# A change to a kernel

A Trainium2 kernel in raw Bass. Each change is traced through the code before it is run; then its result is given, and at the end why.

## The inputs

From the reference program:

~~~python
kernel_name = 'mk_adj_preln_d4_adj_r2_c3cbf2'
~~~

The reference program's inputs, by name, type and shape:

~~~text
x: float32 [64, 128, 256]
adj: float32 [128, 128]
L0_gnn_Wq: float32 [256, 256]
L0_gnn_Wk: float32 [256, 256]
L0_gnn_Wv: float32 [256, 256]
L1_gnn_W: float32 [256, 256]
L1_gnn_a: float32 [512, 1]
L1_gnn_beta: float32 [1]
L2_gnn_weight: float32 [256, 256]
L2_gnn_bias: float32 [256]
L3_gnn_Wq: float32 [256, 256]
L3_gnn_bq: float32 [256]
L3_gnn_Wk: float32 [256, 256]
L3_gnn_bk: float32 [256]
L3_gnn_Wv: float32 [256, 256]
L3_gnn_bv: float32 [256]
L3_gnn_Wo: float32 [256, 256]
L3_gnn_bo: float32 [256]
~~~

## The kernel

This version passes the check below. Parts that the changes do not touch are left out, as marked.

~~~python
from contextlib import ExitStack
import numpy as np
import concourse.bass as bass
from concourse import mybir
F32 = mybir.dt.float32
F32R = mybir.dt.float32r
ALU = mybir.AluOpType
ACT = mybir.ActivationFunctionType
AX_X = mybir.AxisListType.X
def gnn_stack_kernel(nc, x, adj, w):
    GRAPHS, N, D = x.shape
    PAIRS = GRAPHS // 2
    C = D // 128
    HEADS = 8
    HD = D // HEADS
    R = 128 // HD
    EPS = 1e-5
    ALPHA = 0.2
    QSCALE = float(HD) ** -0.5
    out = w["out"]
    assert N == 128 and C == 2 and HD == 32 and GRAPHS % 2 == 0
    with ExitStack() as ctx:
        def sb(name, shape, dt=F32):
# ... lines 24 to 39 stand in the diff
        mbias = sb("mbias", [128, N])
        wq3 = [sb(f"wq3_{k}", [128, C, D], F32R) for k in range(2)]
        wk3 = [sb(f"wk3_{k}", [128, C, D], F32R) for k in range(2)]
        wv3 = [sb(f"wv3_{k}", [128, C, D], F32R) for k in range(2)]
        wo3 = [sb(f"wo3_{k}", [128, C, D], F32R) for k in range(2)]
# ... lines 45 to 48 left out
        mv = sb("mv", [128, 2, 2, 2])
        vare = sb("vare", [128, 2, 2])
        nmean = sb("nmean", [128, 2, 2])
        rstd = sb("rstd", [128, 2, 2])
        shift = sb("shift", [128, 2, 2])
        xn = sb("xn", [128, 2, D])
        xn2 = sb("xn2", [128, 2, D])
        hT = sb("hT", [128, C, 2, N])
# ... lines 57 to 64 stand in the diff
        rels = [sb(f"rels{k}", [128, 2, N], F32R) for k in range(2)]
        vals = [oTs[k][:, :, :, :].rearrange("p g c n -> p g (c n)") for k in range(2)]
        norm2 = sb("norm2", [128, 2])
        rnorm = sb("rnorm", [128, 2])
        wide = sb("wide", [128, R, 2 * C, N])
        prob = sb("prob", [128, R, 2 * C, N])
# ... lines 71 to 73 left out
        small = sb("small", [128, 64])
        adj_pair = adj_sb[:, :].unsqueeze(1).to_broadcast([128, 2, N])
        mbias_quad = mbias[:, :].unsqueeze(1).to_broadcast([128, 2 * C, N])
        xnb = [xn, xn2]
        def x_of(p, g):
            return xs[:, bass.ds(2 * p + g, 1), :].rearrange("p a d -> p (a d)")
        def x_pair(p):
            return xs[:, bass.ds(2 * p, 2), :]
        def since(n):
            return max(n, 0) if isinstance(n, int) else n
        def moments(dve, p, dve_step, b=0):
            for g in range(2):
                ins = nc.vector.bn_stats(stats[:, b, g, :], x_of(p, g))
            ins.then_inc(dve_step, 1)
        def mean_variance(dve, p, dve_step, b=0):
            dve.wait_ge(dve_step, 1)
            dve.wait_ge(dve_step, 2 * p + 1)
            for g in range(2):
                ins = nc.vector.bn_aggr(mv[:, b, g, :], stats[:, b, g, :])
# ... lines 93 to 100 stand in the diff
            root_argument(dve, p, dve_step, stats_ready, b)
        def inverse_root(pool, p, stats_ready, rstd_ready, b=0):
            pool.wait_ge(stats_ready, p + 1)
            nc.gpsimd.tensor_tensor(rstd[:, b, :], vare[:, b, :], mhalf[:, :], ALU.pow).then_inc(rstd_ready, 1)
        def root_and_shift(pool, p, stats_ready, rstd_ready, shift_ready, b=0):
            inverse_root(pool, p, stats_ready, rstd_ready, b)
            pool.wait_ge(rstd_ready, p + 1)
            nc.gpsimd.tensor_tensor(shift[:, b, :], nmean[:, b, :], rstd[:, b, :], ALU.mult).then_inc(shift_ready, 1)
        def transposes(pe_ps, src=xn):
            for c in range(C):
                for g in range(2):
                    ins = nc.tensor.transpose(pe_ps[:, c * 2 * N + g * N:c * 2 * N + (g + 1) * N],
                                              src[:, g, c * 128:(c + 1) * 128], ident[:, :])
            return ins
        hT_high = hTs[0][:, :, :, :].rearrange("p c g n -> p (c g n)")
        hT_low = hTs[1][:, :, :, :].rearrange("p c g n -> p (c g n)")
        hT_flat = hT[:, :, :, :].rearrange("p c g n -> p (c g n)")
        x_first, x_second, x_loaded = sem("l0_x_first"), sem("l0_x_second"), sem("l0_x_loaded")
        xn_ready, tr_done, hT_ready = sem("l0_xn_ready"), sem("l0_tr_done"), sem("l0_hT_ready")
# ... lines 120 to 123 left out
        stats_ready, rstd_ready = sem("l0_stats_ready"), sem("l0_rstd_ready")
        out_done, x_done, dstep = sem("l0_out_done"), sem("l0_x_done"), sem("l0_dve_step")
        l0_x_done = x_done
# ... lines 127 to 130 left out
        c_zeros, c_ident, c_ones, c_mhalf = sem("c_zeros"), sem("c_ident"), sem("c_ones"), sem("c_mhalf")
        m_done, turned, wa_done, adjT_done = sem("c_m_done"), sem("c_turned"), sem("c_wa_done"), sem("c_adjT_done")
        c_high, c_low = sem("c_high"), sem("c_low")
        w1T_ready, deg_step, deg_root, adjn_ready = sem("c_w1T_ready"), sem("c_deg_step"), sem("c_deg_root"), sem("c_adjn_ready")
        FIRST = 4
        HT, MM, WV, W1, WA, AT = bank[0], bank[7], bank[3], bank[4], bank[5], bank[6]
        raw = [sb(f"raw{k}", [128, C, D]) for k in range(5)]
        with ExitStack() as cctx:
            def tmp(name, shape):
                return cctx.enter_context(nc.sbuf_tensor(name, shape, F32))
# ... lines 141 to 148 left out
            with nc.Block() as block:
# ... lines 150 to 202 left out
                def _(dve):
# ... lines 204 to 227 left out
                    nc.vector.tensor_scalar(adjn[:, :], adj_sb[:, :], deg[:, 3:4], None, ALU.mult).then_inc(adjn_ready, 1)
# ... lines 229 to 232 left out
                    dve.wait_ge(rstd_ready, 2)
# ... lines 234 to 236 left out
                    ins.then_inc(xn_ready, 1)
                    layer_norm_stats(dve, 2, dstep, stats_ready)
                    dve.wait_ge(adjT_done, 1)
                    nc.vector.tensor_scalar(nadjT[:, :], AT[:, 0:N], deg[:, 3:4], None, ALU.mult)
                    dve.wait_ge(rows_loaded, 96)
# ... lines 242 to 251 stand in the diff
                    act.dma_start(xs[:, 0:2, :], x[0:2, :, :].rearrange("g n d -> n g d")).then_inc(x_first, 16)
                    act.dma_start(xs[:, 2:2 * FIRST, :], x[2:2 * FIRST, :, :].rearrange("g n d -> n g d")).then_inc(x_second, 16)
                    for k, name in enumerate(("L2_gnn_bias", "L3_gnn_bv", "L3_gnn_bo")):
                        act.dma_start(rows[:, k, :], w[name].rearrange("(o n) -> o n", o=1).to_broadcast([128, D])).then_inc(rows_loaded, 16)
                    act.dma_start(beta[:, :], w["L1_gnn_beta"].rearrange("(o n) -> o n", o=1).to_broadcast([128, 1])).then_inc(rows_loaded, 16)
# ... lines 257 to 260 left out
                    nc.scalar.copy(m_qk[0][:, :, :], as_chunks(MM)).then_inc(c_high, 1)
                    act.wait_ge(tr_done, 1)
                    nc.scalar.activation(hT_high, HT[:, :], ACT.Relu).then_inc(high_ready, 1)
# ... lines 264 to 267 left out
        l1_stats_ready, l1_rstd_ready, l1_shift_ready = sem("l1_stats_ready"), sem("l1_rstd_ready"), sem("l1_shift_ready")
        l1_xn_ready, l1_tr_done, l1_hT_ready, l1_step = sem("l1_xn_ready"), sem("l1_tr_done"), sem("l1_hT_ready"), sem("l1_dve_step")
        l2_stats_ready, l2_rstd_ready, l2_shift_ready = sem("l2_stats_ready"), sem("l2_rstd_ready"), sem("l2_shift_ready")
        l2_xn_ready, l2_yt_done, l2_step = sem("l2_xn_ready"), sem("l2_yt_done"), sem("l2_dve_step")
        l2_high_ready, l2_yt_ready = sem("l2_high_ready"), sem("l2_yt_ready")
        yT_high = [yTs[b][0][:, :, :, :].rearrange("p c g n -> p (c g n)") for b in range(2)]
        yT_low = [yTs[b][1][:, :, :, :].rearrange("p c g n -> p (c g n)") for b in range(2)]
        l3_stats_ready, l3_rstd_ready, l3_step = sem("l3_stats_ready"), sem("l3_rstd_ready"), sem("l3_dve_step")
        l3_xn_ready, l3_tr_done, l3_high_ready, l3_low_ready = sem("l3_xn_ready"), sem("l3_tr_done"), sem("l3_high_ready"), sem("l3_low_ready")
        def relu_norm(act, p, b, dst, shift_ready):
            act.wait_ge(shift_ready, p + 1)
            for g in range(2):
                ins = nc.scalar.activation(dst[:, g, :], x_of(p, g), ACT.Relu, bias=shift[:, b, g:g + 1],
                                           scale=rstd[:, b, g:g + 1])
            return ins
        def centre(pool, p, b, rstd_ready, xn_ready):
            pool.wait_ge(rstd_ready, p + 1)
            for g in range(2):
                ins = nc.gpsimd.tensor_scalar(xnb[b][:, g, :], xs[:, 2 * p + g, :], nmean[:, b, g:g + 1],
                                              rstd[:, b, g:g + 1], ALU.add, ALU.mult)
            ins.then_inc(xn_ready, 1)
        def gather_nodes(pe, ps, p, src, xn_ready):
            pe.wait_ge(xn_ready, p + 1)
            for c in range(C):
                for g in range(2):
                    ins = nc.tensor.matmul(ps[:, (2 * c + g) * N:(2 * c + g + 1) * N],
                                           src[:, g, c * 128:(c + 1) * 128], nadjT[:, :], start=True, stop=True)
            return ins
        def node_product(ps_g, weight, g):
            for c in range(C):
                ins = nc.tensor.matmul(ps_g, hT[:, c, g, :], weight[:, c, :], start=(c == 0), stop=(c == C - 1))
            return ins
# ... lines 300 to 313 left out
        HT, TT, VV, RR, NO, OO = bank[0:6]
        with nc.Block() as block:
# ... lines 316 to 324 left out
                def turn(p):
                    pe.wait_ge(xn_ready, p + 1)
                    pe.wait_ge(hT_ready, since(p))
                    transposes(HT).then_inc(tr_done, 1)
# ... lines 329 to 361 left out
                def step(p):
                    t_product(p)
                    turn(p + 1)
                    values(p)
                    relation(p)
                    outputs(p - 1)
# ... lines 368 to 380 left out
            def _(act):
# ... lines 382 to 400 left out
                for k, parts in enumerate((w2, wq3, wk3, wv3, wo3)):
                    act.wait_ge(raw_loaded[k], 16)
                    nc.scalar.copy(parts[0][:, :, :], raw[k][:, :, :]).then_inc(w_high, 1)
# ... lines 404 to 408 left out
                def step(p):
                    copy_t(p)
                    relu_high(p + 1)
                    relu_T(p + 1)
                    copy_v(p)
                    relation_high(p)
                with act.Fori(0, PAIRS // 2 - 1) as j:
# ... lines 416 to 429 stand in the diff
                    pool.wait_ge(relm_ready, p + 1)
                    pool.wait_ge(out_done, since(p))
                    nc.gpsimd.tensor_tensor(relsq[:, :, :], relm[:, :, :], relm[:, :, :], ALU.mult).then_inc(relsq_ready, 1)
                def relation_low(p):
                    pool.wait_ge(relm_high, p + 1)
                    nc.gpsimd.tensor_tensor(rels[1][:, :, :], relm[:, :, :], rels[0][:, :, :].bitcast(F32),
                                            ALU.subtract).then_inc(relm_low, 1)
# ... lines 437 to 442 left out
                def step(p):
                    squares(p)
                    inverse_norm(p - 1)
                    relation_low(p)
                    inverse_root(pool, p + 3, stats_ready, rstd_ready)
                with pool.Fori(0, PAIRS // 2 - 2) as j:
                    step(2 * j + 1)
                    step(2 * j + 2)
                for n, p in enumerate(range(PAIRS - 3, PAIRS)):
# ... lines 452 to 458 stand in the diff
                def statistics(p):
                    if not isinstance(p, int):
                        dve.wait_ge(x_loaded, 16 * (p - FIRST) + 16)
                    layer_norm_stats(dve, p, dstep, stats_ready)
                def normalise(p):
                    dve.wait_ge(rstd_ready, p + 1)
                    dve.wait_ge(tr_done, since(p))
                    for g in range(2):
                        ins = nc.vector.tensor_scalar(xn[:, g, :], x_of(p, g), mv[:, 0, g, 0:1], rstd[:, 0, g:g + 1],
                                                      ALU.subtract, ALU.mult)
                    ins.then_inc(xn_ready, 1)
# ... lines 470 to 473 left out
                def mask(p):
                    dve.wait_ge(rel_done, p + 1)
                    dve.wait_ge(relsq_ready, since(p))
                    dve.wait_ge(relm_low, since(p))
                    nc.vector.tensor_tensor(relm[:, :, :], RR[:, 0:2 * N].rearrange("p (g n) -> p g n", g=2),
                                            adj_pair, ALU.mult).then_inc(relm_ready, 1)
# ... lines 480 to 500 left out
                def step(p):
                    low_part(p + 1)
                    mask(p)
                    normalise(p + 2)
                    low_v(p)
                    copy_norm2(p - 1)
                    statistics(p + 3)
                    update(p - 1)
# ... lines 509 to 511 left out
                for n, p in enumerate(range(PAIRS - 3, PAIRS)):
# ... lines 513 to 519 left out
                    if n < 2:
                        layer_norm_stats(dve, n, l1_step, l1_stats_ready, n % 2)
                    update(p - 1)
                dve.wait_ge(l1_xn_ready, 1)
                layer_norm_stats(dve, 2, l1_step, l1_stats_ready)
                copy_norm2(PAIRS - 1)
# ... lines 526 to 773 stand in the diff
            l2_x_done = x_done
            stats_ready, rstd_ready, shift_ready = l2_stats_ready, l2_rstd_ready, l2_shift_ready
            high_ready = l2_high_ready
            YT, OO, TQ = bank[0:2], bank[2:4], bank[7]
            @block.tensor
            def _(pe):
                def gather(p, b):
                    pe.wait_ge(yt_ready, since(p - 1))
                    gather_nodes(pe, YT[b], p, xnb[b], xn_ready).then_inc(yt_done, 1)
                def outputs(p, b):
                    pe.wait_ge(yt_ready, p + 1)
                    pe.wait_ge(x_done, since(p - 1))
                    for g in range(2):
# ... lines 787 to 798 stand in the diff
                        outputs(4 * j + i - 1, (i + 1) % 2)
                pe.wait_ge(l3_xn_ready, 1)
                transposes(TQ).then_inc(l3_tr_done, 1)
                outputs(PAIRS - 1, 1)
            @block.scalar
            def _(act):
                def normalise(p, b):
                    act.wait_ge(yt_done, since(p - 1))
                    relu_norm(act, p, b, xnb[b], shift_ready).then_inc(xn_ready, 1)
                def copy_high(p, b):
                    act.wait_ge(yt_done, p + 1)
                    act.wait_ge(out_done, since(p - 1))
                    nc.scalar.copy(yT_high[b], YT[b][:, :]).then_inc(high_ready, 1)
# ... lines 812 to 819 left out
                nc.scalar.activation(hT_high, TQ[:, :], ACT.Relu).then_inc(l3_high_ready, 1)
            @block.gpsimd
            def _(pool):
                def add_bias(p):
                    pool.wait_ge(xn_ready, p + 1)
# ... lines 825 to 831 stand in the diff
                        root_and_shift(pool, 4 * j + i, stats_ready, rstd_ready, shift_ready, i % 2)
                        add_bias(4 * j + i - 2)
                inverse_root(pool, 0, l3_stats_ready, l3_rstd_ready)
# ... lines 835 to 840 left out
            def _(dve):
                def low_part(p, b):
                    dve.wait_ge(high_ready, p + 1)
                    nc.vector.tensor_tensor(yT_low[b], YT[b][:, :], yT_high[b].bitcast(F32), ALU.subtract).then_inc(yt_ready, 1)
                def update(p, b):
                    dve.wait_ge(out_done, p + 1)
                    dve.wait_ge(bias_done, p + 1)
                    nc.vector.tensor_tensor(x_pair(p), OO[b][:, :].rearrange("p (g d) -> p g d", g=2), x_pair(p),
                                            ALU.add).then_inc(x_done, 1)
                def step(p, b, first=False, norms=True):
                    if norms:
                        dve.wait_ge(xn_ready, p + 2)
                        moments(dve, p + 3, dstep, 1 - b)
                    if not first:
                        low_part(p, b)
                    if norms:
                        mean_variance(dve, p + 3, dstep, 1 - b)
                    if not first:
# ... lines 859 to 865 stand in the diff
                step(3, 1)
                with dve.Fori(1, PAIRS // 4 - 1) as j:
                    for i in range(4):
                        step(4 * j + i, i % 2)
                for p in range(PAIRS - 4, PAIRS):
                    step(p, p % 2, norms=p + 3 < PAIRS)
                    if p == PAIRS - 3:
                        dve.wait_ge(xn_ready, PAIRS - 1)
# ... lines 874 to 882 left out
                nc.vector.scalar_tensor_tensor(hT_low, TQ[:, :], 0.0, hT_high.bitcast(F32), ALU.max,
                                               ALU.subtract).then_inc(l3_low_ready, 1)
# ... lines 885 to 887 left out
            xn_ready, tr_done, dstep = l3_xn_ready, l3_tr_done, l3_step
            q_done, q_ready, k_done, k_ready = sem("l3_q_done"), sem("l3_q_ready"), sem("l3_k_done"), sem("l3_k_ready")
            v_done, v_ready, s_done, s_masked = sem("l3_v_done"), sem("l3_v_ready"), sem("l3_s_done"), sem("l3_s_masked")
            high_ready, low_ready, o_high_ready = l3_high_ready, l3_low_ready, sem("l3_o_high_ready")
            nmax_ready, exp_done, rinv_ready = sem("l3_nmax_ready"), sem("l3_exp_done"), sem("l3_rinv_ready")
            prob_ready, pt_done, pt_ready = sem("l3_prob_ready"), sem("l3_pt_done"), sem("l3_pt_ready")
            o_done, o_ready, y_done, x_done = sem("l3_o_done"), sem("l3_o_ready"), sem("l3_y_done"), sem("l3_x_done")
            stats_ready, rstd_ready = l3_stats_ready, l3_rstd_ready
            bias_done, stored = sem("l3_bias_done"), sem("l3_stored")
# ... lines 897 to 903 stand in the diff
            def has(p, low, high=PAIRS):
                return not isinstance(p, int) or low <= p < high
            @block.tensor
            def _(pe):
                def turn(p, b):
                    pe.wait_ge(xn_ready, p + 1)
                    pe.wait_ge(q_ready, since(p))
                    transposes(TQ, xnb[b]).then_inc(tr_done, 1)
# ... lines 912 to 934 left out
                def turn_prob(p, r):
                    pe.wait_ge(prob_ready, R * p + r + 1)
                    pe.wait_ge(pt_ready, since(R * p + r - 1))
                    for i in range(QUAD):
                        ins = nc.tensor.transpose(PT[r % 2][:, i * N:(i + 1) * N], prob[:, r, i, :], ident[:, :])
                    ins.then_inc(pt_done, 1)
                def attend(p, b):
# ... lines 942 to 1011 left out
                def copy_pT(p, r):
                    act.wait_ge(pt_done, R * p + r + 1)
                    act.wait_ge(o_done, since(p))
                    nc.scalar.copy(probT[:, r, :, :].rearrange("p i n -> p (i n)"), PT[r % 2][:, :]).then_inc(pt_ready, 1)
# ... lines 1016 to 1088 left out
                def inverse(p, r):
                    dve.wait_ge(exp_done, R * p + r + 1)
                    nc.vector.reciprocal(rinv[r], rsum[r]).then_inc(rinv_ready, 1)
# ... lines 1092 to 1171 left out
~~~

## The check

Each version is built for the chip and then run in the instruction-level simulator with its race detector on. The run must end, and the outputs must be finite and agree with the reference within bounds. A version can fail by a data race, a semaphore race, a deadlock, NaN or inf, wrong values, a read of memory that it has not written, or a refusal by the build. The simulator fills memory that was never written with NaN and refuses most reads of bytes that still belong to an earlier tile. The race detector takes semaphore waits and drains, with what follows from them, as order. Queue order serves between TensorE's matmuls and transposes, except in the row-tile case below; on another engine it does not order a compute instruction's write after an earlier compute instruction's read, whatever the distance. It also counts as data races, when nothing orders them, two engines on one PSUM bank and 32-partition quadrant, reads included; two matmuls from different row tiles of one tiling mode into one bank and quadrant; and two Pool instructions in which different Q7 cores both read or both write the same 16 partitions, the cores being counted from each operand's start partition. A wait on an engine's compute instruction covers its earlier compute instructions. Most reads of SBUF or PSUM bytes last written under another tensor's name are refused, padding included.

## Change 1, to the kernel above

~~~diff
--- before.py
+++ after.py
@@ -24,16 +24,17 @@
             return ctx.enter_context(nc.sbuf_tensor(name, shape, dt))
         def sem(name):
             return ctx.enter_context(nc.semaphore(name))
-        bank = [ctx.enter_context(nc.psum_tensor(f"bank{i}", [128, 512], F32)) for i in range(8)]
+        banks = ctx.enter_context(nc.psum_tensor("bank", [128, 8, 512], F32))
+        bank = [banks[:, i, :] for i in range(8)]
         xs = sb("xs", [128, GRAPHS, D])
         ident = sb("ident", [128, 128])
         ones = sb("ones", [128, 128])
         adj_sb = sb("adj_sb", [128, N])
         m_qk = [sb(f"m_qk{k}", [128, C, D], F32R) for k in range(2)]
         wv0T = [sb(f"wv0T{k}", [128, C, D], F32R) for k in range(2)]
-        w1 = sb("w1", [128, C, D + 1])
-        wa2 = sb("wa2", [128, C, N])
+        w1 = sb("w1", [128, C, D + 2])
         beta = sb("beta", [128, 1])
+        beta_ident = sb("beta_ident", [128, N])
         nadjT = sb("nadjT", [128, N])
         w2 = [sb(f"w2_{k}", [128, C, D], F32R) for k in range(2)]
         rows = sb("rows", [128, 3, D])
@@ -57,8 +58,15 @@
         hTs = [sb(f"hTs{k}", [128, C, 2, N], F32R) for k in range(2)]
         yTs = [[sb(f"yTs{b}{k}", [128, C, 2, N], F32R) for k in range(2)] for b in range(2)]
         tT = sb("tT", [128, C, 2, N])
-        val = sb("val", [128, 2, D + 1])
-        val1 = sb("val1", [128, 2, D + 1])
+        valb = [sb(f"val{b}", [128, 2, D + 2]) for b in range(4)]
+        val = valb[0]
+        sum_e = sb("sum_e", [128, 2, N])
+        leaky_e = sb("leaky_e", [128, 2, N])
+        masked_e = sb("masked_e", [128, 2, N])
+        exp_e = sb("exp_e", [128, 2, N])
+        att = sb("att", [128, 2, N])
+        attT = sb("attT", [128, 2, N])
+        exp_u = sb("exp_u", [128, 2, D])
         relm = sb("relm", [128, 2, N])
         oTs = [sb(f"oTs{k}", [128, 2, C, N], F32R) for k in range(2)]
         relsq = sb("relsq", [128, 2, N])
@@ -93,8 +101,9 @@
             ins.then_inc(dve_step, 1)
         def root_argument(dve, p, dve_step, stats_ready, b=0):
             dve.wait_ge(dve_step, 2 * p + 2)
-            nc.vector.tensor_scalar(nmean[:, b, :], mv[:, b, :, 0], -1.0, None, ALU.mult)
-            nc.vector.tensor_scalar(vare[:, b, :], mv[:, b, :, 1], EPS, None, ALU.add).then_inc(stats_ready, 1)
+            mean, var = mv[:, b, :, 0], mv[:, b, :, 1]
+            nc.vector.scalar_tensor_tensor(nmean[:, b, :], mean, -2.0, mean, ALU.mult, ALU.add)
+            nc.vector.scalar_tensor_tensor(vare[:, b, :], var, EPS, var, ALU.add, ALU.max).then_inc(stats_ready, 1)
         def layer_norm_stats(dve, p, dve_step, stats_ready, b=0):
             moments(dve, p, dve_step, b)
             mean_variance(dve, p, dve_step, b)
@@ -242,10 +251,10 @@
                     nc.vector.tensor_scalar(bq[:, :], bq[:, :], QSCALE, None, ALU.mult)
                     dve.wait_ge(c_ones, 1)
                     dve.wait_ge(wa_done, 1)
-                    nc.vector.tensor_copy(w1[:, :, D:D + 1], WA[:, 0:2 * C:2].unsqueeze(2))
-                    for c in range(C):
-                        ins = nc.vector.tensor_scalar(wa2[:, c, :], ones[:, :], WA[:, 2 * c + 1:2 * c + 2], None, ALU.mult)
-                    ins.then_inc(c_low, 1)
+                    nc.vector.tensor_copy(w1[:, :, D:D + 2], WA[:, 0:2 * C].rearrange("p (c k) -> p c k", k=2))
+                    dve.wait_ge(c_ident, 1)
+                    nc.vector.tensor_scalar(beta_ident[:, :], ident[:, :], beta[:, 0:1], None, ALU.mult)
+                    nc.vector.tensor_scalar(rows[:, 0, :], rows[:, 0, :], -1.0, None, ALU.add).then_inc(c_low, 1)
                     dve.wait_ge(c_low, 1)
                 @block.scalar
                 def _(act):
@@ -416,14 +425,11 @@
                     step(2 * j + 1)
                     step(2 * j + 2)
                 copy_t(PAIRS - 1)
-                act.wait_ge(tr_done, PAIRS)
-                relu_norm(act, 0, 0, xn, l1_shift_ready).then_inc(l1_xn_ready, 1)
                 copy_v(PAIRS - 1)
                 relation_high(PAIRS - 1)
                 act.wait_ge(l1_tr_done, 1)
                 act.wait_ge(rel_done, PAIRS)
-                nc.scalar.copy(hT_flat, HT[:, :]).then_inc(l1_hT_ready, 1)
-                relu_norm(act, 1, 1, xn, l1_shift_ready).then_inc(l1_xn_ready, 1)
+                nc.scalar.activation(hT_flat, HT[:, :], ACT.Relu).then_inc(l1_hT_ready, 1)
             @block.gpsimd
             def _(pool):
                 def squares(p):
@@ -452,7 +458,11 @@
                     squares(p)
                     inverse_norm(p - 1)
                     relation_low(p)
-                    root_and_shift(pool, n, l1_stats_ready, l1_rstd_ready, l1_shift_ready, n % 2)
+                    if n > 0:
+                        inverse_root(pool, n - 1, l1_stats_ready, l1_rstd_ready, (n - 1) % 2)
+                        if n == 1:
+                            pool.wait_ge(tr_done, PAIRS)
+                        centre(pool, n - 1, (n - 1) % 2, l1_rstd_ready, l1_xn_ready)
                 inverse_norm(PAIRS - 1)
             @block.vector
             def _(dve):
@@ -526,248 +536,205 @@
                 update(PAIRS - 1)
             xn_ready, tr_done, hT_ready, dstep = l1_xn_ready, l1_tr_done, l1_hT_ready, l1_step
             h_done, val_ready, e_done = sem("l1_h_done"), sem("l1_val_ready"), sem("l1_e_done")
-            e_ready, em_ready, nmax_ready = sem("l1_e_ready"), sem("l1_em_ready"), sem("l1_nmax_ready")
-            prob_ready, pt_done, pt_ready, att_done = sem("l1_prob_ready"), sem("l1_pt_done"), sem("l1_pt_ready"), sem("l1_att_done")
-            l1_pt_ready = pt_ready
-            rinv_ready, bh_ready, u_ready, umin_ready = sem("l1_rinv_ready"), sem("l1_bh_ready"), sem("l1_u_ready"), sem("l1_umin_ready")
-            eu_ready, elu_ready, x_done = sem("l1_eu_ready"), sem("l1_elu_ready"), sem("l1_x_done")
-            l1_x_done = x_done
-            leaky_ready = sem("l1_leaky_ready")
-            stats_ready, rstd_ready, shift_ready = l1_stats_ready, l1_rstd_ready, l1_shift_ready
-            HT, HG, PT, EE, UU = bank[0], (bank[1], bank[2]), bank[3], bank[4], bank[5]
-            valb = [val, val1]
-            bh = [wide[:, b, :, :].rearrange("p a n -> p (a n)").rearrange("p (g d) -> p g d", g=2) for b in range(2)]
-            u_sb = wide[:, 2, :, :].rearrange("p a n -> p (a n)")
-            umin = wide[:, 3, :, :].rearrange("p a n -> p (a n)")
-            eu = prob[:, 0, :, :].rearrange("p a n -> p (a n)")
-            elu = prob[:, 1, :, :].rearrange("p a n -> p (a n)")
-            e_sb, em, p1, p1T = (prob[:, 2 + k // 2, 2 * (k % 2):2 * (k % 2) + 2, :] for k in range(4))
-            el = tT[:, 1, :, :]
-            nmax, rsum, rinv = small[:, 0:2], small[:, 2:4], small[:, 4:6]
+            e_ready, leaky_ready, em_ready, nmax_ready = sem("l1_e_ready"), sem("l1_leaky_ready"), sem("l1_em_ready"), sem("l1_nmax_ready")
+            exp_ready, rinv_ready, prob_ready = sem("l1_exp_ready"), sem("l1_rinv_ready"), sem("l1_prob_ready")
+            pt_done, pt_ready, att_done = sem("l1_pt_done"), sem("l1_pt_ready"), sem("l1_att_done")
+            eu_ready, clip_ready, added, x_done = sem("l1_eu_ready"), sem("l1_clip_ready"), sem("l1_added"), sem("l1_x_done")
+            l1_pt_ready, l1_x_done, l1_att_done = pt_ready, x_done, att_done
+            stats_ready, rstd_ready = l1_stats_ready, l1_rstd_ready
+            HT, HG, PT, EE, UU = bank[0], banks[:, 1:3, :], bank[3], bank[4], bank[5:8]
+            nmax, rsum, rinv, emax = small[:, 0:2], small[:, 2:4], small[:, 4:6], small[:, 6:8]
+            def attend(p):
+                nc.tensor.wait_ge(l1_pt_ready, p + 1)
+                nc.tensor.wait_ge(l1_x_done, since(p - 2))
+                for g in range(2):
+                    ins = nc.tensor.matmul(UU[p % 3][:, g * D:(g + 1) * D], attT[:, g, :], valb[p % 4][:, g, 0:D], start=True, stop=True)
+                ins.then_inc(l1_att_done, 1)
             @block.tensor
             def _(pe):
-                def turn(p):
-                    pe.wait_ge(xn_ready, p + 1)
-                    transposes(HT).then_inc(tr_done, 1)
                 def product(p):
                     pe.wait_ge(hT_ready, p + 1)
                     pe.wait_ge(val_ready, since(p))
                     for g in range(2):
-                        ins = node_product(HG[g][:, 0:D + 1], w1, g)
+                        ins = node_product(HG[:, g, 0:D + 2], w1, g)
                     ins.then_inc(h_done, 1)
                 def turn_prob(p):
                     pe.wait_ge(prob_ready, p + 1)
-                    pe.wait_ge(pt_ready, since(p))
-                    for g in range(2):
-                        ins = nc.tensor.transpose(PT[:, g * N:(g + 1) * N], p1[:, g, :], ident[:, :])
+                    pe.wait_ge(l1_pt_ready, since(p))
+                    for g in range(2):
+                        ins = nc.tensor.transpose(PT[:, g * N:(g + 1) * N], att[:, g, :], ident[:, :])
                     ins.then_inc(pt_done, 1)
+                def turn(p):
+                    pe.wait_ge(xn_ready, p + 1)
+                    transposes(HT, xnb[p % 2]).then_inc(tr_done, 1)
                 def spread(p):
+                    pe.wait_ge(val_ready, p + 1)
                     pe.wait_ge(e_ready, since(p))
-                    for c in range(C):
-                        ins = nc.tensor.matmul(EE[:, 0:2 * N], wa2[:, c, :], hT[:, c, :, :].rearrange("p g n -> p (g n)"),
-                                               start=(c == 0), stop=(c == C - 1))
+                    for g in range(2):
+                        ins = nc.tensor.transpose(EE[:, g * N:(g + 1) * N],
+                                                  valb[p % 4][:, g, D + 1:D + 2].to_broadcast([128, N]), ident[:, :])
                     ins.then_inc(e_done, 1)
-                def attend(p, b):
-                    pe.wait_ge(pt_ready, p + 1)
-                    pe.wait_ge(u_ready, since(p))
-                    for g in range(2):
-                        ins = nc.tensor.matmul(UU[:, g * D:(g + 1) * D], p1T[:, g, :], valb[b][:, g, 0:D], start=True, stop=True)
-                    ins.then_inc(att_done, 1)
-                def step(p, b, first=False, last=False, before=None):
+                def step(p):
                     product(p)
-                    if not first:
-                        turn_prob(p - 1)
-                    if before is not None:
-                        pe.wait_ge(before, PAIRS)
-                    spread(p)
-                    if not last:
+                    if p >= 2:
+                        turn_prob(p - 2)
+                    if p + 1 < PAIRS:
                         turn(p + 1)
                     else:
                         gather_nodes(pe, HT, 0, xn, l2_xn_ready).then_inc(l2_yt_done, 1)
-                    if not first:
-                        attend(p - 1, 1 - b)
-                step(0, 0, first=True, before=l0_x_done)
-                step(1, 1)
-                with pe.Fori(0, PAIRS // 4 - 1) as j:
-                    for i in range(4):
-                        step(4 * j + 2 + i, i % 2)
-                step(PAIRS - 2, 0)
-                step(PAIRS - 1, 1, last=True)
+                    spread(p)
+                    if p >= 2:
+                        attend(p - 2)
+                pe.wait_ge(l0_x_done, PAIRS)
+                for p in range(PAIRS):
+                    step(p)
+                pe.wait_ge(val_ready, PAIRS)
+                gather_nodes(pe, bank[1], 1, xn2, l2_xn_ready).then_inc(l2_yt_done, 1)
+                turn_prob(PAIRS - 2)
+                attend(PAIRS - 2)
                 turn_prob(PAIRS - 1)
-                pe.wait_ge(val_ready, PAIRS)
-                gather_nodes(pe, HG[0], 1, xn2, l2_xn_ready).then_inc(l2_yt_done, 1)
-                attend(PAIRS - 1, 1)
             @block.scalar
             def _(act):
-                def normalise(p, b):
-                    act.wait_ge(tr_done, since(p))
-                    relu_norm(act, p, b, xn, shift_ready).then_inc(xn_ready, 1)
+                def copy_h(p):
+                    act.wait_ge(h_done, p + 1)
+                    act.wait_ge(att_done, since(p - 3))
+                    nc.scalar.copy(valb[p % 4][:, :, :], HG[:, :, 0:D + 2]).then_inc(val_ready, 1)
+                def copy_pT(p):
+                    act.wait_ge(pt_done, p + 1)
+                    act.wait_ge(att_done, since(p))
+                    nc.scalar.copy(attT[:, :, :], PT[:, 0:2 * N].rearrange("p (g n) -> p g n", g=2)).then_inc(pt_ready, 1)
                 def copy_hT(p):
                     act.wait_ge(tr_done, p + 1)
-                    act.wait_ge(e_done, since(p))
-                    nc.scalar.copy(hT_flat, HT[:, :]).then_inc(hT_ready, 1)
-                def copy_h(p, b):
-                    act.wait_ge(h_done, p + 1)
-                    act.wait_ge(att_done, since(p - 1))
-                    act.wait_ge(bh_ready, since(p - 1))
-                    for g in range(2):
-                        ins = nc.scalar.copy(valb[b][:, g, :], HG[g][:, 0:D + 1])
-                    ins.then_inc(val_ready, 1)
-                def add_s1(p, b):
+                    nc.scalar.activation(hT_flat, HT[:, :], ACT.Relu).then_inc(hT_ready, 1)
+                def softmax_exp(p):
+                    act.wait_ge(nmax_ready, p + 1)
+                    act.wait_ge(prob_ready, since(p))
+                    for g in range(2):
+                        ins = nc.scalar.activation(exp_e[:, g, :], masked_e[:, g, :], ACT.Exp, bias=nmax[:, g:g + 1],
+                                                   accum_out=rsum[:, g:g + 1])
+                    ins.then_inc(exp_ready, 1)
+                def elu_exp(p):
+                    act.wait_ge(att_done, p + 1)
+                    act.wait_ge(added, since(p))
+                    nc.scalar.activation(exp_u[:, :, :].rearrange("p g d -> p (g d)"), UU[p % 3][:, :], ACT.Exp).then_inc(eu_ready, 1)
+                def add_s1(p):
                     act.wait_ge(e_done, p + 1)
                     act.wait_ge(leaky_ready, since(p))
                     act.wait_ge(val_ready, p + 1)
                     for g in range(2):
-                        ins = nc.scalar.activation(e_sb[:, g, :], EE[:, g * N:(g + 1) * N], ACT.Identity,
-                                                   bias=valb[b][:, g, D:D + 1])
+                        ins = nc.scalar.activation(sum_e[:, g, :], EE[:, g * N:(g + 1) * N], ACT.Identity,
+                                                   bias=valb[p % 4][:, g, D:D + 1])
                     ins.then_inc(e_ready, 1)
-                def softmax_exp(p):
-                    act.wait_ge(nmax_ready, p + 1)
-                    act.wait_ge(pt_done, since(p))
-                    act.wait_ge(rinv_ready, since(p))
-                    for g in range(2):
-                        ins = nc.scalar.activation(p1[:, g, :], em[:, g, :], ACT.Exp, bias=nmax[:, g:g + 1],
-                                                   accum_out=rsum[:, g:g + 1])
-                    ins.then_inc(prob_ready, 1)
-                def elu_exp(p):
-                    act.wait_ge(umin_ready, p + 1)
-                    act.wait_ge(elu_ready, since(p))
-                    nc.scalar.activation(eu, umin, ACT.Exp).then_inc(eu_ready, 1)
-                def step(p, b, lag=2, last=False, norms=True):
-                    copy_h(p, b)
-                    if lag >= 2:
-                        elu_exp(p - 2)
-                    add_s1(p, b)
-                    if not last:
+                def step(p):
+                    copy_h(p)
+                    if p >= 2:
+                        copy_pT(p - 2)
+                    if p + 1 < PAIRS:
                         copy_hT(p + 1)
-                    if norms:
-                        normalise(p + 2, b)
-                    elif not last:
-                        act.wait_ge(tr_done, PAIRS)
-                        relu_norm(act, 0, 0, xn, l2_shift_ready).then_inc(l2_xn_ready, 1)
-                    else:
-                        relu_norm(act, 1, 1, xn2, l2_shift_ready).then_inc(l2_xn_ready, 1)
-                    softmax_exp(p)
-                step(0, 0, lag=0)
-                step(1, 1, lag=1)
-                step(2, 0)
-                step(3, 1)
-                with act.Fori(1, PAIRS // 4 - 1) as j:
-                    for i in range(4):
-                        step(4 * j + i, i % 2)
-                step(PAIRS - 4, 0)
-                step(PAIRS - 3, 1)
-                step(PAIRS - 2, 0, norms=False)
-                step(PAIRS - 1, 1, last=True, norms=False)
-                elu_exp(PAIRS - 2)
+                    if p >= PAIRS - 2:
+                        q = p + 2 - PAIRS
+                        act.wait_ge(tr_done, PAIRS - 1 + q)
+                        relu_norm(act, q, q, xnb[q], l2_shift_ready).then_inc(l2_xn_ready, 1)
+                    if p >= 1:
+                        softmax_exp(p - 1)
+                    if p >= 3:
+                        elu_exp(p - 3)
+                    add_s1(p)
+                for p in range(PAIRS):
+                    step(p)
+                copy_pT(PAIRS - 2)
+                softmax_exp(PAIRS - 1)
                 act.wait_ge(l2_yt_done, 1)
                 nc.scalar.copy(yT_high[0], HT[:, :]).then_inc(l2_high_ready, 1)
+                elu_exp(PAIRS - 3)
                 act.wait_ge(l2_yt_done, 2)
-                nc.scalar.copy(yT_high[1], HG[0][:, :]).then_inc(l2_high_ready, 1)
+                nc.scalar.copy(yT_high[1], bank[1][:, :]).then_inc(l2_high_ready, 1)
+                copy_pT(PAIRS - 1)
                 relu_norm(act, 2, 0, xn, l2_shift_ready).then_inc(l2_xn_ready, 1)
+                elu_exp(PAIRS - 2)
                 elu_exp(PAIRS - 1)
             @block.gpsimd
             def _(pool):
-                def beta_h(p, b):
-                    pool.wait_ge(val_ready, p + 1)
-                    pool.wait_ge(u_ready, since(p - 1))
-                    nc.gpsimd.tensor_tensor(bh[b], valb[b][:, :, 0:D], beta[:, :].unsqueeze(2).to_broadcast([128, 2, D]), ALU.mult).then_inc(bh_ready, 1)
                 def add(p):
-                    pool.wait_ge(elu_ready, p + 1)
-                    nc.gpsimd.tensor_tensor(x_pair(p), x_pair(p), elu.rearrange("p (g d) -> p g d", g=2),
-                                            ALU.add).then_inc(x_done, 1)
-                def step(p, b, lag=2, norms=True):
-                    beta_h(p, b)
-                    if norms:
-                        root_and_shift(pool, p + 3, stats_ready, rstd_ready, shift_ready, 1 - b)
+                    pool.wait_ge(eu_ready, p + 1)
+                    nc.gpsimd.tensor_scalar(exp_u[:, :, :], exp_u[:, :, :], 1.0, 0.0, ALU.min, ALU.max).then_inc(clip_ready, 1)
+                    pool.wait_ge(clip_ready, p + 1)
+                    nc.gpsimd.tensor_tensor(x_pair(p), x_pair(p), exp_u[:, :, :], ALU.add).then_inc(added, 1)
+                for p in range(PAIRS + 1):
+                    if p + 2 < PAIRS:
+                        inverse_root(pool, p + 2, stats_ready, rstd_ready, p % 2)
+                        pool.wait_ge(tr_done, p + 1)
+                        centre(pool, p + 2, p % 2, l1_rstd_ready, l1_xn_ready)
                     else:
-                        root_and_shift(pool, p + 3 - PAIRS, l2_stats_ready, l2_rstd_ready, l2_shift_ready, 1 - b)
-                    if lag >= 2:
-                        add(p - 2)
-                step(0, 0, lag=0)
-                step(1, 1, lag=1)
-                step(2, 0)
-                step(3, 1)
-                with pool.Fori(1, PAIRS // 4 - 1) as j:
-                    for i in range(4):
-                        step(4 * j + i, i % 2)
-                for p in range(PAIRS - 4, PAIRS):
-                    step(p, p % 2, norms=p + 3 < PAIRS)
+                        root_and_shift(pool, p + 2 - PAIRS, l2_stats_ready, l2_rstd_ready, l2_shift_ready, p % 2)
+                    if p >= 4:
+                        add(p - 4)
+                add(PAIRS - 3)
+                root_and_shift(pool, 3, l2_stats_ready, l2_rstd_ready, l2_shift_ready, 1)
                 add(PAIRS - 2)
                 add(PAIRS - 1)
             @block.vector
             def _(dve):
-                def copy_pT(p):
-                    dve.wait_ge(pt_done, p + 1)
-                    dve.wait_ge(att_done, since(p))
-                    nc.vector.tensor_copy(p1T, PT[:, 0:2 * N].rearrange("p (g n) -> p g n", g=2)).then_inc(pt_ready, 1)
+                def mask_max(p):
+                    dve.wait_ge(e_ready, p + 1)
+                    nc.vector.scalar_tensor_tensor(leaky_e[:, :, :], sum_e[:, :, :], ALPHA, sum_e[:, :, :], ALU.mult,
+                                                   ALU.max).then_inc(leaky_ready, 1)
+                    dve.wait_ge(leaky_ready, p + 1)
+                    dve.wait_ge(exp_ready, since(p))
+                    for g in range(2):
+                        ins = nc.vector.tensor_tensor_reduce(out=masked_e[:, g, :], in0=leaky_e[:, g, :], in1=adj_sb[:, :],
+                                                             scale=1.0, scalar=-3e38, op0=ALU.mult, op1=ALU.max,
+                                                             accum_out=emax[:, g:g + 1])
+                    ins.then_inc(em_ready, 1)
+                    dve.wait_ge(em_ready, p + 1)
+                    nc.vector.scalar_tensor_tensor(nmax, emax, -2.0, emax, ALU.mult, ALU.add).then_inc(nmax_ready, 1)
+                def inverse(p):
+                    dve.wait_ge(exp_ready, p + 1)
                     nc.vector.reciprocal(rinv, rsum).then_inc(rinv_ready, 1)
-                def elu_max(p):
-                    dve.wait_ge(eu_ready, p + 1)
-                    dve.wait_ge(x_done, since(p))
-                    nc.vector.scalar_tensor_tensor(elu, eu, -1.0, u_sb, ALU.add, ALU.max).then_inc(elu_ready, 1)
-                def leaky(p):
-                    dve.wait_ge(e_ready, p + 1)
-                    nc.vector.scalar_tensor_tensor(el, e_sb, ALPHA, e_sb, ALU.mult, ALU.max).then_inc(leaky_ready, 1)
-                def mask(p):
-                    dve.wait_ge(leaky_ready, p + 1)
-                    dve.wait_ge(prob_ready, since(p))
-                    nc.vector.tensor_tensor(em, el, adj_pair, ALU.mult).then_inc(em_ready, 1)
-                def maximum(p):
-                    dve.wait_ge(em_ready, p + 1)
-                    nc.vector.tensor_reduce(nmax, em, AX_X, ALU.max, negate=True).then_inc(nmax_ready, 1)
-                def gather(p, b):
-                    dve.wait_ge(att_done, p + 1)
-                    dve.wait_ge(bh_ready, p + 1)
+                def attention(p):
                     dve.wait_ge(rinv_ready, p + 1)
-                    dve.wait_ge(elu_ready, since(p))
-                    for g in range(2):
-                        ins = nc.vector.scalar_tensor_tensor(u_sb[:, g * D:(g + 1) * D], UU[:, g * D:(g + 1) * D],
-                                                             rinv[:, g:g + 1], bh[b][:, g, :], ALU.mult, ALU.add)
-                    ins.then_inc(u_ready, 1)
-                    dve.wait_ge(u_ready, p + 1)
-                    dve.wait_ge(eu_ready, since(p))
-                    nc.vector.tensor_scalar(umin, u_sb, 0.0, None, ALU.min).then_inc(umin_ready, 1)
-                def step(p, b, lag=2, norms=True, last=False):
-                    if lag >= 2:
-                        gather(p - 2, b)
-                    if norms:
-                        ahead, step_sem, ready_sem = p + 3, dstep, stats_ready
-                        dve.wait_ge(xn_ready, p + 2)
-                    else:
+                    dve.wait_ge(pt_done, since(p))
+                    for g in range(2):
+                        ins = nc.vector.scalar_tensor_tensor(att[:, g, :], exp_e[:, g, :], rinv[:, g:g + 1], beta_ident[:, :],
+                                                             ALU.mult, ALU.add)
+                    ins.then_inc(prob_ready, 1)
+                def elu(p):
+                    dve.wait_ge(added, p + 1)
+                    nc.vector.scalar_tensor_tensor(x_pair(p), UU[p % 3][:, :].rearrange("p (g d) -> p g d", g=2), 0.0, x_pair(p),
+                                                   ALU.max, ALU.add).then_inc(x_done, 1)
+                def step(p):
+                    ahead, step_sem, ready_sem, freed, when = p + 3, dstep, stats_ready, xn_ready, p + 2
+                    if p + 3 >= PAIRS:
                         ahead, step_sem, ready_sem = p + 3 - PAIRS, l2_step, l2_stats_ready
-                        if last:
-                            dve.wait_ge(l2_xn_ready, 1)
-                        else:
-                            dve.wait_ge(xn_ready, p + 2)
-                    moments(dve, ahead, step_sem, 1 - b)
-                    if lag >= 1:
-                        copy_pT(p - 1)
-                    if lag >= 2:
-                        elu_max(p - 2)
-                    leaky(p)
-                    mean_variance(dve, ahead, step_sem, 1 - b)
-                    mask(p)
-                    root_argument(dve, ahead, step_sem, ready_sem, 1 - b)
-                    maximum(p)
-                step(0, 0, lag=0)
-                step(1, 1, lag=1)
-                step(2, 0)
-                step(3, 1)
-                with dve.Fori(1, PAIRS // 4 - 1) as j:
-                    for i in range(4):
-                        step(4 * j + i, i % 2)
-                for p in range(PAIRS - 4, PAIRS):
-                    step(p, p % 2, norms=p + 3 < PAIRS, last=p == PAIRS - 1)
-                gather(PAIRS - 2, 0)
-                copy_pT(PAIRS - 1)
-                elu_max(PAIRS - 2)
+                        if ahead == 2:
+                            freed, when = l2_xn_ready, 1
+                    if p >= 1:
+                        mask_max(p - 1)
+                    dve.wait_ge(freed, when)
+                    moments(dve, ahead, step_sem, (p + 1) % 2)
+                    if p >= 1:
+                        inverse(p - 1)
+                    mean_variance(dve, ahead, step_sem, (p + 1) % 2)
+                    if p >= 1:
+                        attention(p - 1)
+                    root_argument(dve, ahead, step_sem, ready_sem, (p + 1) % 2)
+                    if p >= 4:
+                        elu(p - 4)
+                for p in range(PAIRS):
+                    step(p)
+                mask_max(PAIRS - 1)
+                inverse(PAIRS - 1)
                 dve.wait_ge(l2_high_ready, 1)
                 nc.vector.tensor_tensor(yT_low[0], HT[:, :], yT_high[0].bitcast(F32), ALU.subtract).then_inc(l2_yt_ready, 1)
-                gather(PAIRS - 1, 1)
+                attention(PAIRS - 1)
+                elu(PAIRS - 4)
                 dve.wait_ge(l2_high_ready, 2)
-                nc.vector.tensor_tensor(yT_low[1], HG[0][:, :], yT_high[1].bitcast(F32), ALU.subtract).then_inc(l2_yt_ready, 1)
-                elu_max(PAIRS - 1)
+                nc.vector.tensor_tensor(yT_low[1], bank[1][:, :], yT_high[1].bitcast(F32), ALU.subtract).then_inc(l2_yt_ready, 1)
+                dve.wait_ge(l2_xn_ready, 2)
+                layer_norm_stats(dve, 3, l2_step, l2_stats_ready, 1)
+                elu(PAIRS - 3)
+                elu(PAIRS - 2)
+                elu(PAIRS - 1)
             xn_ready, yt_done, dstep = l2_xn_ready, l2_yt_done, l2_step
             yt_ready, out_done = l2_yt_ready, sem("l2_out_done")
             bias_done, x_done = sem("l2_bias_done"), sem("l2_x_done")
@@ -787,12 +754,11 @@
                         ins = split_product(OO[b][:, g * D:(g + 1) * D], lambda k, c: yTs[b][k][:, c, g, :],
                                             lambda k, c: w2[k][:, c, :])
                     ins.then_inc(out_done, 1)
-                pe.wait_ge(val_ready, PAIRS)
-                pe.wait_ge(l1_pt_ready, PAIRS)
-                for p in range(1, 4):
-                    if p > 1:
-                        gather(p, p % 2)
-                    outputs(p - 1, (p - 1) % 2)
+                outputs(0, 0)
+                attend(PAIRS - 1)
+                for p in range(1, 3):
+                    gather(p + 1, (p + 1) % 2)
+                    outputs(p, p % 2)
                 with pe.Fori(1, PAIRS // 4) as j:
                     for i in range(4):
                         gather(4 * j + i, i % 2)
@@ -825,7 +791,6 @@
                     nc.gpsimd.tensor_tensor(x_pair(p), x_pair(p), rows[:, 0:1, :].to_broadcast([128, 2, D]),
                                             ALU.add).then_inc(bias_done, 1)
                 add_bias(0)
-                root_and_shift(pool, 3, stats_ready, rstd_ready, shift_ready, 1)
                 add_bias(1)
                 with pool.Fori(1, PAIRS // 4) as j:
                     for i in range(4):
@@ -859,7 +824,6 @@
                         update(p - 2, b)
                     if norms:
                         root_argument(dve, p + 3, dstep, stats_ready, 1 - b)
-                step(0, 0, first=True)
                 dve.wait_ge(l1_x_done, PAIRS)
                 step(1, 1, first=True)
                 step(2, 0)
@@ -897,7 +861,6 @@
             SS, PT, OT, TQ = bank[0:4], bank[4:6], bank[6], bank[7]
             KK, VV, YY = SS[0], SS[1], OT
             QUAD = 2 * C
-            valb = [val, val1]
             nmax = [small[:, QUAD * r:QUAD * (r + 1)] for r in range(R)]
             rsum = [small[:, 16 + QUAD * r:16 + QUAD * (r + 1)] for r in range(R)]
             rinv = [small[:, 32 + QUAD * r:32 + QUAD * (r + 1)] for r in range(R)]
~~~

### Trace

1. Hunks in order.
   - PSUM becomes one tensor `banks` [128, 8, 512], with `bank[i]` a slice of it.
   - `w1` widens to D+2, `wa2` goes, `beta_ident` arrives.
   - Four `valb` tiles of width D+2, plus `sum_e`, `leaky_e`, `masked_e`, `exp_e`, `att`, `attT`, `exp_u`.
   - `root_argument` is rewritten with `scalar_tensor_tensor`.
   - The setup fills `w1` columns D and D+1, fills `beta_ident`, and subtracts 1 from `rows[:, 0, :]`.
   - At the layer 0 tail, ACT loses two `relu_norm` calls and Pool gains `inverse_root` and `centre` into xn/xn2.
   - Layer 1 is rewritten, unrolled, with UU on banks 5 to 7.
   - Layer 2 gains `attend(PAIRS - 1)` and loses stats 3 and two waits. Layer 3 loses its own `valb`.

2. Arithmetic. `mean * -2 + mean` is -mean; `(var + EPS) max var` is var + EPS. `WA[:, 0:2 * C]` split as (c k) puts the old even columns at D and the old odd ones at D+1. The transpose of column D+1 broadcast over N gives out[i, j] = s2[j], what `wa2` produced. Adding `beta_ident` to `att` folds beta·h into the attention matmul. ELU becomes max(u,0) + min(exp u,1), one too large; layer 2 normalises x, which a constant shift does not alter, and its bias row now carries the -1. Values agree. exp(u) is no longer clamped first, but u is a mix of normalised features and should stay far from 88.

3. Setup order. `beta` and `rows` are behind `rows_loaded` 96, `ident` behind the new `c_ident` wait, WA behind `wa_done`. The last of the three writes increments `c_low`, which covers the earlier two. The Block ends before layer 1 begins. Closed.

4. Does Pool's earlier `centre(0)` let PE overwrite HT while ACT or DVE still reads it? The old ACT `relu_norm` came after ACT's own HT reads; now Pool waits only `tr_done, PAIRS` there. PE's tail lines are left out. At n = 1, however, Pool first runs `relation_low(PAIRS-2)`, waiting `relm_high` PAIRS-1. ACT's `relation_high(PAIRS-2)` follows `relu_high(PAIRS-1)` and `relu_T(PAIRS-1)` in its step. It also depends on `mask(PAIRS-2)`, which DVE issues after `low_part(PAIRS-1)`. All HT readers are therefore done before `l1_xn_ready` becomes 1.

5. Statistics slots, b = p % 2. DVE step p handles p+3 after `xn_ready >= p+2`, so `centre(p+1)`, same slot, has finished with `nmean` and `rstd`. Pool's next `inverse_root` on that slot waits for those stats, so its own earlier read is ordered. For layer 2: stats 0 and 1 wait for `centre(PAIRS-2)` and `centre(PAIRS-1)`, stats 2 for `l2_xn_ready` 1, stats 3 for 2. Each matches the last reader of its slot.

6. xn buffers. `centre(p+2)` waits `tr_done` p+1, the transpose of pair p from the same buffer. Layer 2's `relu_norm(q)` waits `tr_done` PAIRS-1+q, the matching parity. `relu_norm(2)` follows `l2_yt_done` 1.

7. valb, four deep. `copy_h(p)` waits `att_done` p-3, so `attend(p-4)` is finished; on PE it is issued after `spread(p-2)`, which waited `e_ready` p-2, so `add_s1(p-4)` is finished too. HG is rewritten by `product(p+1)` only after `val_ready` p+1. hT is overwritten by `copy_hT(p+1)` after `h_done` p+1; spread no longer reads hT.

8. UU, three banks. `attend(p)` waits `l1_x_done` p-2, meaning `elu(p-3)` read the bank. ACT's read and DVE's read of one bank are chained: `eu_ready`, `clip_ready`, `added`, then `elu`. `attend(0)` follows the PE wait `l0_x_done, PAIRS`, which also covers the layer 0 bank 1 to 5 readers issued before that update. No bank collision appears.

9. Softmax buffers. `masked_e` and nmax wait `exp_ready` p; `sum_e` waits `leaky_ready`; `exp_e` and rsum wait `prob_ready`; `att` waits `pt_done`; `attT` waits `att_done`. rinv is rewritten only after `exp_ready` p+1, behind `prob_ready` p. The emax rewrite is behind `exp_ready` p, hence nmax's completion. The Trainium skill warns in its VectorE page that a DRAIN does not make a same-engine read after write safe; each such pair here has a wait (`leaky_ready`, `em_ready`, `rinv_ready`).

10. x in place. Pool's `add(p)` writes x_pair(p) after Pool's `centre(p)` read it; the wait on `clip_ready`, raised by a later Pool instruction, covers that. DVE's moments of layer 2 pair 2 at PAIRS-1 follow `elu(2)` at step 6; `mask_max(PAIRS-2)` waits its own `leaky_ready` in between. For pair 3, `mask_max(PAIRS-1)` does the same.

11. Cycle check, middle trip p. PE spread(p) needs `copy_h(p)`, which needs product(p) and attend(p-4). ACT `copy_pT(p-2)` needs turn_prob(p-2), issued before spread(p), needing DVE step p-1. That step needs `softmax_exp(p-2)` from ACT step p-1 and `centre(p)` from Pool trip p-2. ACT `elu_exp(p-3)` needs add(p-4) from Pool trip p, whose `inverse_root(p+2)` needs DVE step p-1. All point backwards.

12. Cycle check, tail. Pool trip PAIRS needs stats 2, from DVE step PAIRS-1, which needs `l2_xn_ready` 1 from ACT step PAIRS-2. ACT `copy_pT(PAIRS-1)` needs DVE `attention(PAIRS-1)`, after yT_low[0], which needs yT_high[0], issued earlier on ACT. PE `outputs(0, 0)` needs only yT_low[0]; then `attend(PAIRS - 1)` needs `pt_ready` PAIRS and `elu(PAIRS-4)`, placed before DVE's wait for `l2_high_ready` 2. `elu_exp(PAIRS-1)` follows. Stats 3 precedes elu(PAIRS-3), and Pool's root 3 sits before add(PAIRS-2). No cycle.

13. Layer 2's removed waits. `val_ready` PAIRS is waited in layer 1's PE tail before bank 1 is gathered; bank 2 shares it. Bank 3 is PT: `attend(PAIRS - 1)` waits `pt_ready` PAIRS before `outputs(1, 1)`. `attend` uses `l1_` names, so later rebinding does not touch it.

14. Legality. Pool touches no PSUM operand. Every matmul output stays in one bank (258 or 512 columns). The `tensor_tensor_reduce` call with seed -3e38 is new to the printed code, and its acceptance cannot be read off here. SBUF grows by about 12 KiB; the total cannot be formed.

15. Weighing: no race, cycle or wrong value was found. The riskiest new access is Pool's `centre(0)` releasing HT, closed by `pool.wait_ge(relm_high, p + 1)`. Residual risk lies in space, the new vector call and left-out lines. The forecast is a pass.

Verdict before the run: it passes the check (chance of passing: 80 in 100).

### Result

The version passed the check. It also gave the right result on a Trainium2 chip.

## Why change 1 passed

A near version failed with a data race:

~~~text
PsumBankConflict: PSUM bank conflict (core 0): PE WRITE(bank) and the earlier Activation READ(bank) both use PSUM bank 3, partitions 0-31, and nothing orders them: the earlier instruction is Activation instruction #186 and engine PE is only synchronized with Activation instructions through #184.
Prior Instruction I-1424 : ACT Activation out=[dt.float32@sum_e_set+128:[[256, 128], [1, 128]]] in=[dt.float32@bank_set+1920:[[4096, 128], [1, 128]], dt.float32@val1_set+514:[[516, 128], [1, 1]], 1, 0] func=ActivationFunctionType.Identity  update:S[l1_e_ready]++1
[cut]
~~~

From that version to this one (the hunks that bear on the fault; 8 others are left out):

~~~diff
--- before.py
+++ after.py
@@ -543,13 +543,11 @@
             l1_pt_ready, l1_x_done, l1_att_done = pt_ready, x_done, att_done
             stats_ready, rstd_ready = l1_stats_ready, l1_rstd_ready
-            HT, HG, PT, EE, UU = bank[0], banks[:, 1:3, :], bank[3][:, 0:2 * N], bank[3][:, 2 * N:4 * N], bank[4:8]
+            HT, HG, PT, EE, UU = bank[0], banks[:, 1:3, :], bank[3], bank[4], bank[5:8]
             nmax, rsum, rinv, emax = small[:, 0:2], small[:, 2:4], small[:, 4:6], small[:, 6:8]
-            def has(p, low, high=PAIRS):
-                return not isinstance(p, int) or low <= p < high
-            def attend(p, b):
+            def attend(p):
                 nc.tensor.wait_ge(l1_pt_ready, p + 1)
-                nc.tensor.wait_ge(l1_x_done, since(p - 3))
+                nc.tensor.wait_ge(l1_x_done, since(p - 2))
                 for g in range(2):
-                    ins = nc.tensor.matmul(UU[b][:, g * D:(g + 1) * D], attT[:, g, :], valb[b][:, g, 0:D], start=True, stop=True)
+                    ins = nc.tensor.matmul(UU[p % 3][:, g * D:(g + 1) * D], attT[:, g, :], valb[p % 4][:, g, 0:D], start=True, stop=True)
                 ins.then_inc(l1_att_done, 1)
             @block.tensor
~~~

The place that could most easily break is the pairing of PT and EE. PE issues `turn_prob(p - 2)` while ACT may still be in `add_s1(p - 1)`. Its waits, `prob_ready` at p-1 and `l1_pt_ready` at p-2, reach ACT only as far as `softmax_exp(p - 2)`, which stands before `add_s1(p - 1)` in the same ACT step. The `e_ready` wait stands only in `spread(p)`, which comes later.

What keeps this right is `PT, EE, UU = bank[3], bank[4], bank[5:8]`: PT and EE are in different banks. PT is then guarded by `pt_ready` and EE by `e_ready`.

The near version put both in `bank[3]`. The message's ACT read starts at element 1920 = 3·512 + 384, the g = 1 half of EE, with bias `val1`. It is `add_s1`, likely of pair 1. The PE write is likely `turn_prob(0)`. The last ordered ACT instruction, #184, is likely the second exponential of `softmax_exp(0)`; #186 is the read.

The deciding rule is the PSUM page's: guard by bank and quadrant, not by address. The message agrees. Giving EE its own bank leaves UU three, hence `p % 3` and `l1_x_done` at p-2.

The trace in hindsight. Step 8 came nearest, with 13: it paired `attend(p)` with `elu(p-3)` over three banks. But "No bank collision appears" was said without pairing `turn_prob` against `add_s1`, the near version's fault; steps 1 and 13 only place UU and PT. The trace ranked `centre(0)` as riskiest instead.

Step 14 is false: "(258 or 512 columns)". The layer 1 outputs printed are 258, 256 or 128 columns wide; the one-bank conclusion stands. Its 12 KiB recounts as 11,832 bytes.

Step 4 leaned on left-out DVE tail lines and the left-out body of `relation_high`. The pass settles, for the build, the space doubt and the `tensor_tensor_reduce` doubt.

To carry over. When a change reassigns PSUM banks, pair every writer with every reader of the same bank, including those of other buffers in it, and check that a wait reaches the last such reader rather than an earlier instruction on its engine.
